# A change to a kernel

A Trainium2 kernel in raw Bass. Each change is traced through the code before it is run; then its result is given, and at the end why.

## The inputs

From the reference program:

~~~python
kernel_name = 'mk_seq_postln_d1_jaxref_r4_90f761'
_drawn_inputs = setup_inputs
def setup_inputs(seed: int=0):
    np.random.seed(seed)
    _w = jnp.asarray
    def _L0_attn_setup():
        import jax, jax.numpy as jnp
        import numpy as np
        NUM_HEADS = 16
        ATT_WINDOW = 128
        GLOBAL_SIZE = 64
        key = jax.random.key(seed)
        ks = jax.random.split(key, 10)
        B, S, HID = (1, 512, 256)
        w = lambda k: jax.random.normal(k, (HID, HID), jnp.float32) * 0.02
        b = lambda k: jax.random.normal(k, (HID,), jnp.float32) * 0.02
        return {'x': jax.random.normal(ks[0], (B, S, HID), jnp.float32), 'wq': w(ks[1]), 'bq': b(ks[2]), 'wk': w(ks[3]), 'bk': b(ks[4]), 'wv': w(ks[5]), 'bv': b(ks[6]), 'wo': w(ks[7]), 'bo': b(ks[8])}
    _L0_attn_in = _L0_attn_setup()
    def _L0_ffn_setup():
        import jax, jax.numpy as jnp
        import numpy as np
        B, T, D, E, H = (8, 512, 256, 8, 64)
        LN_EPS = 1e-05
        key = jax.random.key(seed)
        ks = jax.random.split(key, 4)
        return {'x': jax.random.normal(ks[0], (B, T, D), dtype=jnp.float32), 'Wg': jax.random.normal(ks[1], (E, D), dtype=jnp.float32) * 0.02, 'ln_scale': jnp.ones((E, D), dtype=jnp.float32), 'ln_bias': jnp.zeros((E, D), dtype=jnp.float32), 'W1': jax.random.normal(ks[2], (E, D, H), dtype=jnp.float32) * 0.02, 'b1': jnp.zeros((E, H), dtype=jnp.float32), 'W2': jax.random.normal(ks[3], (E, H, D), dtype=jnp.float32) * 0.02, 'b2': jnp.zeros((E, D), dtype=jnp.float32)}
    _L0_ffn_in = _L0_ffn_setup()
    _d = {'L0_attn_x': _L0_attn_in['x'], 'L0_attn_wq': _L0_attn_in['wq'], 'L0_attn_bq': _L0_attn_in['bq'], 'L0_attn_wk': _L0_attn_in['wk'], 'L0_attn_bk': _L0_attn_in['bk'], 'L0_attn_wv': _L0_attn_in['wv'], 'L0_attn_bv': _L0_attn_in['bv'], 'L0_attn_wo': _L0_attn_in['wo'], 'L0_attn_bo': _L0_attn_in['bo'], 'L0_ffn_Wg': _L0_ffn_in['Wg'], 'L0_ffn_ln_scale': _L0_ffn_in['ln_scale'], 'L0_ffn_ln_bias': _L0_ffn_in['ln_bias'], 'L0_ffn_W1': _L0_ffn_in['W1'], 'L0_ffn_b1': _L0_ffn_in['b1'], 'L0_ffn_W2': _L0_ffn_in['W2'], 'L0_ffn_b2': _L0_ffn_in['b2']}
    _x0 = _d['L0_attn_x']
    _d['L0_attn_x'] = jax.random.normal(jax.random.fold_in(jax.random.key(seed), 1), (2, 2048, 256), dtype=_x0.dtype)
    del _x0
    return _d
def setup_inputs(seed=0):
    import zlib
    import numpy as np
    out = dict(_drawn_inputs(seed))
    spreads = {'L0_ffn_ln_scale': (1.0, 0.6),
     'L0_ffn_ln_bias': (0.0, 2.0),
     'L0_ffn_b1': (0.0, 0.8),
     'L0_ffn_b2': (0.0, 0.1)}
    factors = {'L0_attn_wq': 8.0,
     'L0_attn_bq': 8.0,
     'L0_attn_wk': 8.0,
     'L0_attn_bk': 40.745,
     'L0_attn_wv': 8.0,
     'L0_attn_bv': 4.929,
     'L0_attn_wo': 5.678,
     'L0_attn_bo': 5.328}
    for name, (base, spread) in spreads.items():
        noise = np.random.default_rng([zlib.crc32(name.encode()), seed]).standard_normal(out[name].shape)
        drawn = base * np.exp(spread * noise) if base else spread * noise
        out[name] = jnp.asarray(drawn.astype(out[name].dtype))
    for name, factor in factors.items():
        out[name] = (out[name] * factor).astype(out[name].dtype)
    return out
~~~

## The kernel

This version passes the check below. Parts that the changes do not touch are left out, as marked.

~~~python
import concourse.bass as bass
from concourse import mybir
from contextlib import ExitStack
def windowed_attention_then_top1_experts(
    nc: bass.Bass,
    x_dram: bass.AP,
    wq_dram: bass.AP,
    bq_dram: bass.AP,
    wk_dram: bass.AP,
    bk_dram: bass.AP,
    wv_dram: bass.AP,
    bv_dram: bass.AP,
# ... lines 13 to 22 left out
):
# ... lines 24 to 30 left out
    P = 128
    B, S, HID = x_dram.shape
    HEADS = 16
    DH = HID // HEADS
# ... lines 35 to 38 left out
    NW = B * S // WINDOW
    WPB = S // WINDOW
    KC = HID // P
    UNITS = 4
    HPU = HEADS // UNITS
    VP = 32
    VA = DH + 1
    NV = HEADS * VA
    EXW = NV + HEADS
    SCALE = float(DH) ** -0.5
# ... lines 49 to 62 left out
    with ctx:
        def sb(name, shape, dt=fp32):
            return ctx.enter_context(nc.sbuf_tensor(name, shape, dt))
        def sem(name):
            return ctx.enter_context(nc.semaphore(name))
        with ExitStack() as first:
            w_raw = first.enter_context(nc.sbuf_tensor("w_raw", [P, 4, KC, HID], fp32))
            shifted = first.enter_context(nc.sbuf_tensor("shifted", [P, UNITS, HPU * P], fp32))
            probs = first.enter_context(nc.sbuf_tensor("probs", [P, UNITS, HPU * P], fp32))
# ... lines 72 to 75 left out
        wT = sb("wT", [P, 4, KC, HID])
# ... lines 77 to 79 left out
        ident = sb("ident", [P, P])
# ... lines 81 to 89 left out
        zero_w = sb("zero_w", [P, P])
# ... lines 91 to 94 left out
        xgT = sb("xgT", [P, KC, P])
        qg = sb("qg", [P, KC, 2, P])
        kg = sb("kg", [P, KC, P])
        vg = sb("vg", [P, HEADS * VP])
        pg = sb("pg", [P, UNITS, HPU * P])
        mg_raw = sb("mg_raw", [P, HEADS])
        g_row = sb("g_row", [P, EXW])
        table = sb("table", [P, NW * EXW])
        xsum = sb("xsum", [P, B, WPB // 2 * HID])
        xsumT = sb("xsumT", [P, B, KC, P])
        v_all = sb("v_all", [P, B * NV])
# ... lines 106 to 110 left out
        pvT = sb("pvT_t", [P, 512])
# ... lines 112 to 116 left out
        rest = sb("rest_t", [P, 2, NV])
        gl = sb("gl_t", [P, NV])
        num = sb("num_t", [P, 2, NV])
# ... lines 120 to 134 left out
        vecT = sb("vecT", [P, KC, NVEC])
# ... lines 136 to 151 left out
        xhT = xsum[:, 0, :].rearrange("p (b c n) -> p b c n", b=2, c=KC)
# ... lines 153 to 155 left out
        hit = sb("hit", [P, TG, EXPERTS])
        onehot = sb("onehot", [P, TG, 3, EXPERTS], bf16)
        ohT = sb("ohT", [3 * EXPERTS, 2, GT], bf16)
        hT = xsum[:, 1, :].rearrange("p (f n) -> p f n", f=FC)
        hm = table[:, 0:4096].rearrange("p (b f n) -> p b f n", b=2, f=FC)
        ysum = table[:, 4096:6144].rearrange("p (b t n) -> p b t n", b=2, t=TG)
        ystat = sb("ystat", [P, 2, TG, 2])
        yrs = sb("yrs", [P, 2, TG])
        yout = table[:, 6144:8192].rearrange("p (b t n) -> p b t n", b=2, t=TG)
        yvar = sb("yvar", [P, TG])
        ytmp = sb("ytmp", [P, TG])
        scratch = nc.dram_tensor("global_sums", (P, EXW), fp32, kind="Internal").ap()
        ps = ctx.enter_context(nc.psum_tensor("ps", [P, 8, 512], fp32))
        ps_score = [ps[:, 0, :], ps[:, 1, :]]
        ps_dT = [ps[:, 2, :], ps[:, 3, :]]
        ps_xq = ps[:, 4, :]
# ... lines 172 to 177 stand in the diff
            return slice(32 * u, 32 * u + 32)
        def by_head(ap):
            return ap.rearrange("p (c u a) -> p u c a", c=KC, u=UNITS)
        def heads_of(u):
            return [(c, a, 8 * c + 2 * u + a) for c in range(KC) for a in range(2)]
        def keys(ap):
            return ap.rearrange("p (c a j) -> p c a j", c=KC, a=2)
        def wide(ap):
            return ap.rearrange("p (h e) -> p h e", e=VA)
        def padded(ap):
            return ap.rearrange("p (h e) -> p h e", e=VP)
        def row(ap, w, width):
            return ap[:, bass.ds(w * width, width)]
        def need(eng, s, count):
            if not isinstance(count, int) or count > 0:
                eng.wait_ge(s, count)
        ld_xg, ld_bo, ld_gate, ld_w1, ld_w2, ld_b = (
            sem(n) for n in ("ld_xg", "ld_bo", "ld_gate", "ld_w1", "ld_w2", "ld_b"))
        ld_w = [sem(f"ld_proj{i}") for i in range(4)]
        ld_x = [sem(f"ld_x{i}") for i in range(8)]
        pool_const = sem("pool_const")
        dve_const = sem("dve_const")
        consts_ready = sem("consts_ready")
        table_zero = sem("table_zero")
        wT_in_psum = sem("wT_in_psum")
        wqk_ready = sem("wqk_ready")
        wvo_ready = sem("wvo_ready")
        vecT_in_psum = sem("vecT_in_psum")
        vecT_ready = sem("vecT_ready")
        xgT_in_psum = sem("xgT_in_psum")
# ... lines 208 to 214 stand in the diff
        b1_in_psum = sem("b1_in_psum")
        gs_in_psum = sem("gs_in_psum")
        gs_scaled = sem("gs_scaled")
        gs_max = sem("gs_max")
        gs_shifted = sem("gs_shifted")
        gT_in_psum = sem("gT_in_psum")
        g_probs = sem("g_probs")
        g_pv = sem("g_pv")
        g_pvT_ready = sem("g_pvT_ready")
        g_sums_in_psum = sem("g_sums_in_psum")
        g_sums_ready = sem("g_sums_ready")
        g_stored = sem("g_stored")
        guards_in_table = sem("guards_in_table")
        sums_in_table = sem("sums_in_table")
        pool_step = sem("pool_step")
        xsumT_in_psum = sem("xsumT_in_psum")
        xsumT_ready = sem("xsumT_ready")
        vall_in_psum = sem("vall_in_psum")
        vall_ready = sem("vall_ready")
# ... lines 234 to 298 left out
        WQ, WK, WV, WO = range(4)
# ... lines 300 to 325 left out
        def _(sp):
# ... lines 327 to 350 left out
            sp.wait_ge(gs_max, 2 * UNITS)
            sp.dma_start(scratch[:, NV:EXW], g_row[:, NV:EXW]).then_inc(g_stored, 16)
            sp.wait_ge(g_stored, 16)
            sp.wait_ge(table_zero, 1)
            sp.dma_start(to_table[:, :, NV:EXW], by_window[:, :, NV:EXW]).then_inc(guards_in_table, 16)
            sp.wait_ge(g_sums_ready, 1)
            sp.dma_start(scratch[:, 0:NV], g_row[:, 0:NV]).then_inc(g_stored, 16)
            sp.wait_ge(g_stored, 32)
            sp.dma_start(to_table[:, :, 0:NV], by_window[:, :, 0:NV]).then_inc(sums_in_table, 16)
# ... lines 360 to 377 left out
        def _(pool):
            pool.memset(zeros16[:], 0.0).then_inc(pool_const, 1)
            pool.memset(ident[:], 0.0).then_inc(pool_const, 1)
# ... lines 381 to 383 left out
            for m in (ident, ident_b):
# ... lines 385 to 393 left out
            pool.memset(vg[:], 0.0).then_inc(pool_const, 1)
            pool.wait_ge(pool_const, 12)
            pool.memset(padded(va[:].rearrange("p b n -> p (b n)"))[:, :, DH:VA], 1.0).then_inc(pool_const, 1)
            pool.memset(padded(vg[:])[:, :, DH:VA], 1.0).then_inc(pool_const, 1)
            pool.memset(table[:], 0.0).then_inc(table_zero, 1)
            for b in range(B):
# ... lines 400 to 403 left out
                pool.tensor_tensor(xsum[:, b, 0:n], rows[:, base:base + n], rows[:, base + n:base + 2 * n],
                                   ALU.add).then_inc(pool_step, 1)
                k = 1
                while n > HID:
                    n //= 2
                    pool.wait_ge(pool_step, 4 * b + k)
                    done = pool.tensor_tensor(xsum[:, b, 0:n], xsum[:, b, 0:n], xsum[:, b, n:2 * n], ALU.add)
                    done.then_inc(pool_step, 1)
# ... lines 412 to 418 left out
            def step(t, p, steady=False):
# ... lines 420 to 426 left out
                if prev:
# ... lines 428 to 432 left out
                    r = wide(rest[:, 1 - p, :])
                    pool.tensor_tensor(r, r, e[:, 0:HEADS].unsqueeze(2).broadcast_to([P, HEADS, VA]),
                                       ALU.mult).then_inc(rest_step, 1)
                    pool.tensor_tensor(wide(gl[:]), wide(table[:, bass.ds((t - 1) * EXW, NV)]),
                                       e[:, HEADS:2 * HEADS].unsqueeze(2).broadcast_to([P, HEADS, VA]),
# ... lines 438 to 442 left out
                if pp:
                    if not steady and t == 2:
                        pool.wait_ge(out_bias_ready, 1)
# ... lines 446 to 453 left out
                if cur:
# ... lines 455 to 458 left out
                    pool.tensor_tensor(e_arg[:, p, HEADS:2 * HEADS], table[:, bass.ds(t * EXW + NV, HEADS)],
                                       guard[:, p, :], ALU.subtract).then_inc(e_arg_ready, 1)
                if prev:
                    need(pool, aT_in_psum, t - 2)
                    pool.wait_ge(rden_ready, t)
                    pool.tensor_tensor(attn[:, 1 - p, :].rearrange("p (h e) -> p h e", e=DH),
                                       wide(num[:, 1 - p, :])[:, :, 0:DH],
                                       rden[:, 1 - p, :].unsqueeze(2).broadcast_to([P, HEADS, DH]),
# ... lines 467 to 492 left out
        def _(act):
            for i, src in enumerate((wg_dram, ln_scale_dram, ln_bias_dram)):
                act.dma_start(vec_rows[EXPERTS * i:EXPERTS * (i + 1), :], src).then_inc(ld_gate, 16)
            for i, src in enumerate((bq_dram, bk_dram, bv_dram)):
                act.dma_start(vec_rows[3 * EXPERTS + i:3 * EXPERTS + i + 1, :],
                              src.rearrange("(a n) -> a n", a=1)).then_inc(ld_gate, 16)
            act.dma_start(b1_rows[:], b1_dram.rearrange("(c e) h -> c (e h)", e=EPC)).then_inc(ld_gate, 16)
            act.wait_ge(pool_const, 1)
            act.activation(e_val[:, 0, 0:HEADS], zeros16[:], ACT.Exp)
            def copy(dst, src):
                return act.activation(dst, src, ACT.Copy)
            act.wait_ge(xgT_in_psum, 1)
            copy(xgT[:].rearrange("p c n -> p (c n)"), ps[:, 5, 0:HID]).then_inc(xgT_ready, 1)
            act.wait_ge(vecT_in_psum, 1)
            copy(b1[:], ps[:, 4, KC * NVEC:KC * NVEC + FC])
            copy(vecT[:].rearrange("p c n -> p (c n)"), ps[:, 4, 0:KC * NVEC]).then_inc(vecT_ready, 1)
# ... lines 509 to 520 stand in the diff
                    act.activation(xh[:, j, :], row(rows, w, HID), ACT.Copy, scale=rs2[:, bass.ds(w, 1)]).then_inc(xh_ready, 1)
            def evacuate(n, p, pair, more):
                need(act, zT_in_psum, n - 1)
                need(act, low_ready, 2 * (n - 1))
                act.wait_ge(xhT_in_psum, 2 * n + pair + 1)
                act.activation(xhT[:, p, :, pair * 2 * P:(pair + 1) * 2 * P].rearrange("p c (t n) -> p t c n", t=2),
                               group_banks(n)[pair].rearrange("p (t c n) -> p t c n", t=2, c=KC), ACT.Copy).then_inc(xhT_ready, 1)
                if more:
                    scale_rows(n + 1, pair)
            def keep_logits(n):
                need(act, z_in_psum, n)
                act.wait_ge(zT_in_psum, n + 1)
                copy(zT[:], group_banks(n)[2][:, 0:P]).then_inc(zT_ready, 1)
            def keep_onehot(n, p):
                need(act, y_in_psum, 4 * (n - 1))
                act.wait_ge(ohT_in_psum, n + 1)
                act.activation(ohT[:, p, :], group_banks(n)[2][0:3 * EXPERTS, 2 * P:2 * P + GT // 2].bitcast(bf16),
                               ACT.Copy).then_inc(ohT_ready, 1)
            def step(t, p, steady=False):
                nxt, cur, prev, pp = (live(t + k, steady) for k in (1, 0, -1, -2))
                def exp(w, u):
# ... lines 542 to 544 left out
                    act.activation(probs[:, u, :], ps_dT[u % 2], ACT.Exp).then_inc(probs_ready, 1)
# ... lines 546 to 552 left out
                if nxt:
                    need(act, kv_in_psum, t)
                    act.wait_ge(xT_in_psum, t + 2)
                    copy(xT[:, 1 - p, :, :].rearrange("p c n -> p (c n)"), ps_xq[:, 0:HID]).then_inc(xT_ready, 1)
                if prev:
                    exp(t - 1, 3)
                if not steady and t == NW:
                    evacuate(0, 0, 1, True)
                if pp:
                    need(act, o_in_psum, t - 3)
                    act.wait_ge(aT_in_psum, t - 1)
                    copy(aT[:, p, :, :].rearrange("p c n -> p (c n)"), ps_rao[:, 0:HID]).then_inc(aT_ready, 1)
                if nxt:
                    need(act, scores_in_psum, 4 * t)
                    act.wait_ge(kv_in_psum, t + 2)
                    for c in range(KC):
                        last = act.activation(kT[:, 1 - p, c, :], ps_kv[:, c * P:(c + 1) * P], ACT.Identity,
                                              bias=bk_col[:, c:c + 1])
                    last.then_inc(k_ready, 1)
                if cur:
                    exp(t, 0)
                if prev:
                    need(act, sums_in_psum, t - 1)
                    act.wait_ge(pv_in_psum, 4 * t)
                    copy(pvT[:], ps_pv).then_inc(pvT_ready, 1)
                if not steady and t == NW:
                    keep_logits(0)
                if not steady and t == NW - 1:
                    for k in kept:
                        act.wait_ge(k, 16 * (EARLY // 2))
                    act.wait_ge(ln_ready, 1)
                    for pair in range(2):
                        scale_rows(0, pair)
                if not steady and t == NW + 1:
                    keep_onehot(0, 0)
                if nxt:
                    need(act, pv_in_psum, 4 * t)
                    copy(padded(va[:, 1 - p, :])[:, :, 0:DH],
# ... lines 591 to 611 stand in the diff
                for c in range(FC):
                    if cur:
                        need(act, hm_ready, 4 * n + c - 3)
                        act.wait_ge(h_in_psum, 4 * n + c + 1)
                        act.activation(hT[:, c, :], ps[:, c % 2, :], ACT.Gelu, bias=b1s[:, c:c + 1]).then_inc(h_ready, 1)
                    if nxt and c < 2:
                        evacuate(n + 1, 1 - p, c, live_group(n + 2, steady))
                    if nxt and c == 2:
                        keep_logits(n + 1)
                if nxt:
                    keep_onehot(n + 1, 1 - p)
                if not steady and n == 1:
                    for k in kept:
                        act.wait_ge(k, 16 * (NW // 2))
                    act.wait_ge(ln_ready, 2)
            act.wait_ge(ffn_w_ready, 1)
            expert_steps(act, step)
        @block.vector
        def _(dve):
# ... lines 631 to 636 left out
            dve.tensor_scalar(pbits[:, 0:1], pid[:], DH, None, ALU.bitwise_and)
# ... lines 638 to 644 left out
            link(dve.tensor_scalar(q_scale[:, 1, :], pvals[:, 0:1].broadcast_to([P, P]), float(DH), SCALE, ALU.is_equal, ALU.mult))
            for b in range(B):
# ... lines 647 to 650 left out
            for i in (WQ, WK):
                if i == WK:
                    link(dve.memset(zero_w[:], 1.0))
                    link(dve.scalar_tensor_tensor(zero_w[:, 0:P:STRIDE], zero_w[:, 0:P:STRIDE], is_glob[:],
                                                  zero_w[:, 0:P:STRIDE], ALU.subtract, ALU.mult))
                dve.wait_ge(wT_in_psum, i + 1)
                dve.tensor_copy(wT[:, i, :, :].rearrange("p c n -> p (c n)"), ps[:, i, :]).then_inc(wqk_ready, 1)
            dve.tensor_scalar(neg_zero_w[:], zero_w[:], -1.0, None, ALU.mult)
            dve.tensor_scalar(cut_cols[:].rearrange("p h g -> p (h g)"), is_glob[:].broadcast_to([P, HPU * GPW]), CUT, None, ALU.mult)
            for b in range(B):
                dve.tensor_scalar(wide(v_all[:, b * NV:(b + 1) * NV])[:, :, DH], is_glob[:].broadcast_to([P, HEADS]),
# ... lines 662 to 665 left out
            dve.wait_ge(vecT_ready, 1)
# ... lines 667 to 671 left out
            for c in range(KC):
                last = dve.scalar_tensor_tensor(qg[:, c, :, :], ps[:, 6, c * P:(c + 1) * P].unsqueeze(1).broadcast_to([P, 2, P]),
# ... lines 674 to 677 left out
            def scale(u):
                dve.wait_ge(gs_in_psum, u + 1)
                for b in range(B):
                    factor = g_factor[b * GLOBALS:(b + 1) * GLOBALS, b * GLOBALS:(b + 1) * GLOBALS]
                    last = dve.tensor_tensor(in_batch(b, dg[:, u, :]), in_batch(b, ps[:, u, :]),
                                             factor.unsqueeze(1).unsqueeze(1).broadcast_to([GLOBALS, KC, 2, GLOBALS]), ALU.mult)
                last.then_inc(gs_scaled, 1)
            def maximum(u):
                dve.wait_ge(gs_scaled, u + 1)
                for b in range(B):
# ... lines 688 to 690 left out
            def subtract(u):
                dve.wait_ge(gs_max, 2 * UNITS)
                for b in range(B):
                    last = dve.tensor_tensor(in_batch(b, dg[:, u, :]), in_batch(b, dg[:, u, :]),
                                             by_head(g_row[b * GLOBALS:(b + 1) * GLOBALS, NV:EXW])[:, u].unsqueeze(3)
# ... lines 696 to 709 left out
            def factors(first, end, k0, k1):
# ... lines 711 to 713 left out
                for k in range(k0, k1):
                    if k == 0:
                        dve.wait_ge(moments_ready, end)
                        last = dve.tensor_scalar(nx[:, part], var, EPS, None, ALU.add)
                    else:
                        dve.wait_ge(ln_step, (0 if first == 0 else FACTOR_STEPS - 1) + k)
                    if 1 <= k <= n:
                        last = newton_of(k - 1, nx[:, part], r, nt[:, part])
                    if k == n + 1:
                        last = dve.tensor_tensor(var1[:, part], r, r, ALU.mult)
                    if k == n + 2:
                        last = dve.tensor_tensor(var1[:, part], var1[:, part], var, ALU.mult)
                    if k == n + 3:
                        last = dve.tensor_scalar(var1[:, part], var1[:, part], EPS, None, ALU.add)
                    if n + 4 <= k < FACTOR_STEPS - 1:
                        last = newton_of(k - n - 4, var1[:, part], rs2[:, part], nt[:, part])
# ... lines 730 to 735 stand in the diff
                need(dve, low_ready, 2 * (n - 1))
                dve.wait_ge(xhT_ready, 2 * n + pair + 1)
                dve.tensor_copy(xh_part[0][:, p, :, half], xhT[:, p, :, half]).then_inc(high_ready, 1)
            ROUTE_STEPS = 5
            def route(k, n):
                z = group_banks(n)[2][:, P:2 * P].rearrange("p (t e) -> p t e", e=VP)[:, :, 0:EXPERTS]
                dve.wait_ge(z_in_psum, n + 1) if k == 0 else dve.wait_ge(route_step, 4 * n + k)
                if k == 0:
                    dve.tensor_reduce(zmax[:, 0, :], z, op=ALU.max, axis=AX.X).then_inc(route_step, 1)
                if k == 1:
                    dve.tensor_tensor(hit[:], z, zmax[:, 0, :].unsqueeze(2).broadcast_to([P, TG, EXPERTS]),
                                      ALU.is_equal).then_inc(route_step, 1)
                if k == 2:
                    dve.tensor_tensor(hit[:], hit[:], rank[:].unsqueeze(1).broadcast_to([P, TG, EXPERTS]),
                                      ALU.mult).then_inc(route_step, 1)
                if k == 3:
# ... lines 752 to 757 left out
            for u in range(UNITS):
                if u + 1 < UNITS:
                    scale(u + 1)
                maximum(u)
            dve.wait_ge(gs_max, UNITS)
            dve.tensor_scalar(g_row[:, NV:EXW], mg_raw[:], 0.0, None, ALU.max).then_inc(gs_max, UNITS)
            for u in range(UNITS):
                subtract(u)
            def step(t, p, steady=False):
# ... lines 767 to 771 left out
                def bound(u):
# ... lines 773 to 775 left out
                    dve.tensor_tensor(by_head(guard[:, p, :])[:, u], by_head(row_max[:, p, :])[:, u],
                                      by_head(table[:, bass.ds(t * EXW + NV, HEADS)])[:, u], ALU.max).then_inc(guard_ready, 1)
# ... lines 778 to 792 left out
                if cur:
# ... lines 794 to 796 left out
                    dve.tensor_tensor(rest[:, p, :], ps_rao[:, 0:NV], v_all[:, bass.ds(t // WPB * NV, NV)],
# ... lines 798 to 833 left out
                if prev:
# ... lines 835 to 839 left out
                    sums = ps_pv.rearrange("p (u c a e) -> p c u a e", u=UNITS, c=KC, a=2)
                    for c in range(KC):
                        half = slice(c * NV // KC, (c + 1) * NV // KC)
                        view = num[:, 1 - p, half].rearrange("p (u a e) -> p u a e", u=UNITS, a=2)
                        last = dve.tensor_tensor(view, sums[:, c, :, :, 0:VA],
                                                 rest[:, 1 - p, half].rearrange("p (u a e) -> p u a e", u=UNITS, a=2), ALU.add)
                    last.then_inc(num_ready, 1)
                elif pp:
                    dve.wait_ge(bn_ready, t - 1)
                if pp:
                    dve.bn_aggr(mean_var[:, p, :], bn6[:, 0, :]).then_inc(stats_ready, 1)
                if prev:
                    if pp:
                        dve.wait_ge(stats_ready, t - 1)
                    dve.wait_ge(num_ready, t)
                    dve.reciprocal(rden[:, 1 - p, :], wide(num[:, 1 - p, :])[:, :, DH]).then_inc(rden_ready, 1)
                elif pp:
# ... lines 857 to 862 stand in the diff
                    for k in range(ROUTE_STEPS):
                        route(k, 0)
            dve.wait_ge(ld_w1, 16 * KC)
            for c in range(KC):
                last = dve.tensor_tensor(w1s[:, c, :].rearrange("p (e h) -> p e h", h=EH), w1[:, c, :, :],
                                         vecT[:, c, EXPERTS:2 * EXPERTS].unsqueeze(2).broadcast_to([P, EXPERTS, EH]), ALU.mult)
            link(last)
            high, low = w1_part
            link(dve.tensor_copy(high[:], w1s[:]))
            dve.tensor_tensor(low[:], w1s[:], high[:].bitcast(fp32), ALU.subtract)
            step(-1, 1)
            dve.wait_ge(ld_b, 48)
            dve.tensor_scalar(b2_sel[:, 0:1], pvals[:, 1:2], 1.5, None, ALU.is_le)
            dve.tensor_scalar(b2_sel[:, 2:3], pvals[:, 1:2], 3.5, None, ALU.is_ge)
            link(dve.tensor_copy(b2_h[:, 0, :], b2_f[:]))
            link(dve.tensor_tensor(b2_t[:, 0, :], b2_f[:], b2_h[:, 0, :], ALU.subtract))
            link(dve.tensor_copy(b2_h[:, 1, :], b2_t[:, 0, :]))
            link(dve.tensor_tensor(b2_t[:, 1, :], b2_t[:, 0, :], b2_h[:, 1, :], ALU.subtract))
            link(dve.tensor_tensor(b2_sel[:, 1:2], b2_sel[:, 0:1], b2_sel[:, 2:3], ALU.add))
            link(dve.tensor_scalar(b2_sel[:, 1:2], b2_sel[:, 1:2], -1.0, 1.0, ALU.mult, ALU.add))
            rs = slice(0, 3 * EXPERTS)
# ... lines 884 to 897 stand in the diff
                dve.wait_ge(k, 16 * (EARLY // 2))
            dve.wait_ge(b1_in_psum, 1)
            for k in range(EPC):
                part = slice(k * EH, (k + 1) * EH)
                last = dve.tensor_tensor(b1s[part, :], ps[part, 0, k:EPC * FC:EPC], b1[part, :], ALU.add)
            last.then_inc(ffn_w_ready, 1)
            def step(n, p, steady=False):
                nxt, cur, prev, pp = (live_group(n + k, steady) for k in (1, 0, -1, -2))
                y = yrs[:, p, :]
                def newton(k):
                    at = NEWTON_STEPS * (n - 2)
                    if k == 0:
                        dve.wait_ge(ystat_ready, n - 1)
                        last = dve.tensor_scalar(yvar[:], ystat[:, p, :, 1], EPS, None, ALU.add)
                    else:
                        dve.wait_ge(y_newton, at + k)
# ... lines 914 to 922 left out
                def finish(j):
# ... lines 924 to 927 left out
                    dve.scalar_tensor_tensor(ysum[:, 1 - p, j, :], row(rows, w, HID), rs1[:, bass.ds(w, 1)],
                                             ps[:, 4 + j % 2, 0:HID], ALU.mult, ALU.add).then_inc(ysum_ready, 1)
# ... lines 930 to 932 left out
                for c in range(FC):
                    if cur:
# ... lines 935 to 937 left out
                        dve.tensor_tensor(hm[:, p, c, :], ps[:, 2 + c % 2, :], hT[:, c, :], ALU.mult).then_inc(hm_ready, 1)
# ... lines 939 to 969 left out
        def _(pe):
            mm = nc.tensor.matmul
            def product(out, lhsT, rhs):
                for c in range(KC):
                    last = mm(out, lhsT(c), rhs(c), start=(c == 0), stop=(c == KC - 1))
                return last
            pe.wait_ge(pool_const, 6)
            pe.wait_ge(ld_xg, 16)
            for c in range(KC):
                last = nc.tensor.transpose(ps[:, 5, c * P:(c + 1) * P], xg[:, c * P:(c + 1) * P], ident[:])
            last.then_inc(xgT_in_psum, 1)
            for i in range(4):
                pe.wait_ge(ld_w[i], 16)
                for oc in range(KC):
                    for ic in range(KC):
                        last = nc.tensor.transpose(ps[:, i, ic * HID + oc * P:ic * HID + (oc + 1) * P],
                                                   w_raw[:, i, oc, ic * P:(ic + 1) * P], ident[:])
                last.then_inc(wT_in_psum, 1)
            pe.wait_ge(ld_gate, 112)
            for c in range(KC):
                last = nc.tensor.transpose(ps[:, 4, c * NVEC:(c + 1) * NVEC],
                                           vec_rows[:, c * P:(c + 1) * P], ident[0:NVEC, 0:NVEC])
            last = nc.tensor.transpose(ps[:, 4, KC * NVEC:KC * NVEC + FC], b1_rows[:], ident[0:FC, 0:FC])
            last.then_inc(vecT_in_psum, 1)
            pe.wait_ge(xgT_ready, 1)
            pe.wait_ge(wqk_ready, 1)
            for o in range(KC):
                last = product(ps[:, 6, o * P:(o + 1) * P], lambda c: wT[:, WQ, c, o * P:(o + 1) * P], lambda c: xgT[:, c, :])
# ... lines 998 to 1006 stand in the diff
                mm(ps_rao[:, 0:NV], neg_zero_w[:], padded(va[:, 1 - p, :])[:, :, 0:VA], start=True, stop=True).then_inc(r_in_psum, 1)
            def turn_rows(n, pair):
                need(pe, xhT_ready, 2 * n + pair)
                pe.wait_ge(xh_ready, 4 * n + 2 * pair + 2)
                for j in range(2):
                    for k in range(KC):
                        last = nc.tensor.transpose(group_banks(n)[pair][:, (j * KC + k) * P:(j * KC + k + 1) * P],
                                                   xh[:, 2 * pair + j, k * P:(k + 1) * P], ident[:])
                last.then_inc(xhT_in_psum, 1)
            def logits(n, p):
                pe.wait_ge(xhT_ready, 2 * n + 2)
                need(pe, ohT_ready, n)
                for k in range(KC):
                    for j in range(TG):
                        last = mm(group_banks(n)[2][quad(j), 0:P], gate[:, k, :], xhT[:, p, k, j * P:(j + 1) * P],
                                  start=(k == 0), stop=(k == KC - 1), tile_position=(0, 32 * j))
                last.then_inc(zT_in_psum, 1)
            def turn_logits(n):
                pe.wait_ge(zT_ready, n + 1)
                nc.tensor.transpose(group_banks(n)[2][:, P:2 * P], zT[:], ident[:]).then_inc(z_in_psum, 1)
# ... lines 1027 to 1032 left out
            def step(t, p, steady=False):
                nxt, cur, prev, pp = (live(t + k, steady) for k in (1, 0, -1, -2))
                def scores(u):
# ... lines 1036 to 1040 left out
                    for i, (c, a, _) in enumerate(heads_of(u)):
                        last = mm(ps_score[u % 2][:, i * P:(i + 1) * P], qm[quad(u), p, c, a, :], kT[quad(u), p, c, :],
                                  start=True, stop=True)
                    last.then_inc(scores_in_psum, 1)
                def turn(w, u):
                    g = 4 * w + u
                    need(pe, probs_ready, g - 1)
                    pe.wait_ge(cut_ready, g + 1)
                    for i in range(HPU):
                        last = nc.tensor.transpose(ps_dT[u % 2][:, i * P:(i + 1) * P], shifted[:, u, i * P:(i + 1) * P], ident[:])
                    last.then_inc(dT_in_psum, 1)
                def weigh(w, u, pw):
                    pe.wait_ge(probs_ready, 4 * w + u + 1)
                    if u == 0:
                        need(pe, num_ready, w)
                    for i, (_, _, h) in enumerate(heads_of(u)):
                        last = mm(ps_pv[quad(i), u * P:(u + 1) * P], va[:, pw, h * VP:(h + 1) * VP],
                                  probs[:, u, i * P:(i + 1) * P], start=True, stop=True, tile_position=(0, 32 * i))
                    last.then_inc(pv_in_psum, 1)
                if cur:
                    scores(0)
                if prev:
                    turn(t - 1, 2)
# ... lines 1064 to 1070 stand in the diff
                    pe.wait_ge(xs_ready[1 - p], 16 * ((t + 1) // 2 + 1))
                    for c in range(KC):
                        last = nc.tensor.transpose(ps_xq[:, c * P:(c + 1) * P], xs[:, 1 - p, c * P:(c + 1) * P], ident[:])
                    last.then_inc(xT_in_psum, 1)
                if cur:
                    scores(1)
                if prev:
                    turn(t - 1, 3)
                    if not steady and t == NW:
                        turn_rows(0, 1)
                    weigh(t - 1, 1, 1 - p)
                if pp:
                    if cur:
                        pe.wait_ge(rest_ready, t + 1)
                    pe.wait_ge(attn_ready, t - 1)
                    for c in range(KC):
                        last = nc.tensor.transpose(ps_rao[:, c * P:(c + 1) * P], attn[:, p, c * P:(c + 1) * P], ident[:])
                    last.then_inc(aT_in_psum, 1)
                if not steady and t == NW + 1:
                    pe.wait_ge(ld_w1, 16 * KC)
                    for f in range(FC):
                        last = product(ps[:, 0, f * EPC:(f + 1) * EPC],
                                       lambda c: w1[:, c, f * EPC:(f + 1) * EPC, :].rearrange("p e h -> p (e h)"),
                                       lambda c: vecT[:, c, 2 * EXPERTS + f * EPC:2 * EXPERTS + (f + 1) * EPC])
                    last.then_inc(b1_in_psum, 1)
                    turn_onehot(0)
                if nxt:
                    pe.wait_ge(xT_ready, t + 2)
                    for o in range(KC):
                        last = product(ps_xq[:, HID + o * P:HID + (o + 1) * P], lambda c: wT[:, WQ, c, o * P:(o + 1) * P],
                                       lambda c: xT[:, 1 - p, c, :])
                    last.then_inc(q_in_psum, 1)
                    need(pe, v_ready, t + 1)
                    for o in range(KC):
                        product(ps_kv[:, o * P:(o + 1) * P], lambda c: wT[:, WK, c, o * P:(o + 1) * P],
                                lambda c: xT[:, 1 - p, c, :])
                    product(ps_kv[:, HID:2 * HID], lambda c: xT[:, 1 - p, c, :], lambda c: wT[:, WV, c, :]).then_inc(kv_in_psum, 1)
# ... lines 1108 to 1114 stand in the diff
                    weigh(t - 1, 3, 1 - p)
                if not steady and t == NW:
                    logits(0, 0)
                if pp:
                    pe.wait_ge(aT_ready, t - 1)
                    product(ps_rao[:, 0:HID], lambda c: aT[:, p, c, :], lambda c: wT[:, WO, c, :]).then_inc(o_in_psum, 1)
                if cur:
                    scores(3)
                    turn(t, 1)
                if prev:
                    pe.wait_ge(pvT_ready, t)
                    for i in range(UNITS):
                        last = nc.tensor.transpose(ps_pv[:, i * P:(i + 1) * P], pvT[:, i * P:(i + 1) * P], ident[:])
                    last.then_inc(sums_in_psum, 1)
                if not steady and t == NW:
# ... lines 1130 to 1148 stand in the diff
                    last = mm(ps_pv[quad(i), u * P:(u + 1) * P], vg[:, h * VP:(h + 1) * VP], pg[:, u, i * P:(i + 1) * P],
# ... lines 1150 to 1171 stand in the diff
            def step(n, p, steady=False):
                nxt, cur, prev = (live_group(n + k, steady) for k in (1, 0, -1))
                for c in range(FC):
                    if cur:
                        if c == 0:
                            if not steady and n == 0:
                                pe.wait_ge(ffn_w_ready, 1)
                            pe.wait_ge(high_ready, 2 * n + 2)
                            pe.wait_ge(low_ready, 2 * n + 2)
                        need(pe, h_ready, 4 * n + c - 1)
                        terms = [(k, a, b) for k in range(KC) for a, b in ((0, 0), (1, 0), (0, 1))]
                        for i, (k, a, b) in enumerate(terms):
                            last = mm(ps[:, c % 2, :], w1_part[a][:, k, c * P:(c + 1) * P],
                                      xh_part[b][:, p, k, :], start=(i == 0), stop=(i == len(terms) - 1))
                        last.then_inc(h_in_psum, 1)
                        if c == 0:
                            pe.wait_ge(ohT_ready, n + 1)
                        need(pe, hm_ready, 4 * n + c - 1)
                        mm(ps[:, 2 + c % 2, :], pick[:, c, :], ohT[:, p, :], start=True, stop=True).then_inc(mask_in_psum, 1)
# ... lines 1191 to 1198 left out
                    if prev:
# ... lines 1200 to 1203 left out
                        y = ps[:, 4 + c % 2, 0:HID]
                        for f in range(FC):
                            mm(y, hm[:, 1 - p, f, c * P:(c + 1) * P], w2[:, f, :], start=(f == 0), stop=False)
                        mm(y, ohT[:, 1 - p, c * P:(c + 1) * P], b2_stack[:], start=False, stop=True).then_inc(y_in_psum, 1)
# ... lines 1208 to 1232 left out
~~~

## The check

Each version is built for the chip and then run in the instruction-level simulator with its race detector on. The run must end, and the outputs must be finite and agree with the reference within bounds. A version can fail by a data race, a semaphore race, a deadlock, NaN or inf, wrong values, a read of memory that it has not written, or a refusal by the build. The simulator fills memory that was never written with NaN and refuses most reads of bytes that still belong to an earlier tile.

## Change 1, to the kernel above

~~~diff
--- before.py
+++ after.py
@@ -172,6 +172,8 @@
         ps_kv = ps[:, 5, :]
         ps_rao = ps[:, 6, :]
         ps_pv = ps[:, 7, :]
+        def batch_bank(b):
+            return ps_dT[0] if b == 0 else ps_pv
         def group_banks(n):
             return (ps[:, 0, :], ps[:, 1, :], ps[:, 4, :]) if isinstance(n, int) and n == 0 else (ps[:, 6, :], ps[:, 6, :], ps[:, 7, :])
         def quad(u):
@@ -208,7 +210,8 @@
         xgT_ready = sem("xgT_ready")
         qg_in_psum = sem("qg_in_psum")
         qg_ready = sem("qg_ready")
-        kvg_in_psum = sem("kvg_in_psum")
+        kg_in_psum = sem("kg_in_psum")
+        vg_in_psum = sem("vg_in_psum")
         kvg_ready = sem("kvg_ready")
         bias_in_psum = sem("bias_in_psum")
         out_bias_ready = sem("out_bias_ready")
@@ -509,12 +512,17 @@
             for i in (WV, WO):
                 act.wait_ge(wT_in_psum, i + 1)
                 copy(wT[:, i, :, :].rearrange("p c n -> p (c n)"), ps[:, i, :]).then_inc(wvo_ready, 1)
-            act.wait_ge(kvg_in_psum, 1)
+            act.wait_ge(kg_in_psum, 1)
+            act.wait_ge(vecT_ready, 1)
             act.wait_ge(pool_const, 14)
             for c in range(KC):
                 last = act.activation(kg[:, c, :], ps[:, 7, c * P:(c + 1) * P], ACT.Identity, bias=bk_col[:, c:c + 1])
             last.then_inc(kvg_ready, 1)
-            copy(padded(vg[:])[:, :, 0:DH], ps[:, 7, HID:2 * HID].rearrange("p (h e) -> p h e", e=DH)).then_inc(kvg_ready, 1)
+            act.wait_ge(vg_in_psum, 1)
+            copy(padded(vg[:])[:, :, 0:DH], ps[:, 4, HID:2 * HID].rearrange("p (h e) -> p h e", e=DH)).then_inc(kvg_ready, 1)
+            def keep_xsumT(b):
+                act.wait_ge(xsumT_in_psum, b + 1)
+                copy(xsumT[:, b, :, :].rearrange("p c n -> p (c n)"), batch_bank(b)[:, 0:HID]).then_inc(xsumT_ready, 1)
             def scale_rows(n, pair):
                 for j in (2 * pair, 2 * pair + 1):
                     w = TG * n + j
@@ -591,21 +599,20 @@
                          ps_kv[:, HID:2 * HID].rearrange("p (h e) -> p h e", e=DH)).then_inc(v_ready, 1)
                 if cur:
                     exp(t, 1)
+                if not steady and t == 0:
+                    keep_xsumT(1)
             step(-1, 1)
             for u in range(UNITS):
                 act.wait_ge(gT_in_psum, u + 1)
                 act.activation(pg[:, u, :], ps[:, u, :], ACT.Exp).then_inc(g_probs, 1)
             act.wait_ge(g_pv, 1)
             copy(pvT[:], ps_pv).then_inc(g_pvT_ready, 1)
-            for b in range(B):
-                act.wait_ge(xsumT_in_psum, b + 1)
-                copy(xsumT[:, b, :, :].rearrange("p c n -> p (c n)"), ps[:, 2 + b, 0:HID]).then_inc(xsumT_ready, 1)
-                if b == 0:
-                    act.wait_ge(g_sums_in_psum, 1)
-                    for c in range(KC):
-                        last = copy(g_row[:, c * NV // KC:(c + 1) * NV // KC].rearrange("p (u a e) -> p u a e", u=UNITS, a=2),
-                                    ps_pv.rearrange("p (u c a e) -> p c u a e", u=UNITS, c=KC, a=2)[:, c, :, :, 0:VA])
-                    last.then_inc(g_sums_ready, 1)
+            keep_xsumT(0)
+            act.wait_ge(g_sums_in_psum, 1)
+            for c in range(KC):
+                last = copy(g_row[:, c * NV // KC:(c + 1) * NV // KC].rearrange("p (u a e) -> p u a e", u=UNITS, a=2),
+                            ps_pv.rearrange("p (u c a e) -> p c u a e", u=UNITS, c=KC, a=2)[:, c, :, :, 0:VA])
+            last.then_inc(g_sums_ready, 1)
             attention_steps(act, step, first=0)
             def step(n, p, steady=False):
                 nxt, cur, prev = (live_group(n + k, steady) for k in (1, 0, -1))
@@ -730,6 +737,10 @@
                     if k == FACTOR_STEPS - 1:
                         last = dve.tensor_tensor(rs2[:, part], r, rs2[:, part], ALU.mult)
                     last.then_inc(ln_ready if k == FACTOR_STEPS - 1 else ln_step, 1)
+            def keep_values(b):
+                dve.wait_ge(vall_in_psum, b + 1)
+                dve.tensor_copy(wide(v_all[:, b * NV:(b + 1) * NV])[:, :, 0:DH],
+                                batch_bank(b)[:, HID:2 * HID].rearrange("p (h e) -> p h e", e=DH)).then_inc(vall_ready, 1)
             def take_high(n, p, pair):
                 half = slice(pair * 2 * P, (pair + 1) * 2 * P)
                 need(dve, h_in_psum, 4 * (n - 1))
@@ -857,6 +868,8 @@
                     dve.wait_ge(stats_ready, t - 1)
                 if pp:
                     dve.tensor_copy(row(stats, t - 2, 2), mean_var[:, p, :]).then_inc(moments_ready, 1)
+                if not steady and t == 0:
+                    keep_values(1)
                 if not steady and t == NW:
                     for pair in range(2):
                         take_high(0, 0, pair)
@@ -884,14 +897,11 @@
             link(dve.tensor_scalar(b2_t[:, 2, :], b2_t[:, 1, :], b2_sel[rs, 2:3], None, ALU.mult))
             link(dve.scalar_tensor_tensor(b2_t[:, 0, :], b2_h[:, 1, :], b2_sel[rs, 1:2], b2_t[:, 2, :], ALU.mult, ALU.add))
             dve.scalar_tensor_tensor(b2_stack[:], b2_h[:, 0, :], b2_sel[rs, 0:1], b2_t[:, 0, :], ALU.mult, ALU.add)
-            for b in range(B):
-                dve.wait_ge(vall_in_psum, b + 1)
-                dve.tensor_copy(wide(v_all[:, b * NV:(b + 1) * NV])[:, :, 0:DH],
-                                ps[:, 2 + b, HID:2 * HID].rearrange("p (h e) -> p h e", e=DH)).then_inc(vall_ready, 1)
+            keep_values(0)
             dve.wait_ge(bias_in_psum, 1)
             dve.wait_ge(ld_bo, 16)
             dve.tensor_tensor(out_bias[:], ps_pv[:, 0:HID], bo_wide[:], ALU.add).then_inc(out_bias_ready, 1)
-            dve.wait_ge(vall_ready, B)
+            dve.wait_ge(vall_ready, 1)
             dve.wait_ge(guards_in_table, 16)
             attention_steps(dve, step, first=0)
             for k in kept:
@@ -998,9 +1008,18 @@
             last.then_inc(qg_in_psum, 1)
             pe.wait_ge(wqk_ready, 2)
             for o in range(KC):
-                product(ps[:, 7, o * P:(o + 1) * P], lambda c: wT[:, WK, c, o * P:(o + 1) * P], lambda c: xgT[:, c, :])
+                last = product(ps[:, 7, o * P:(o + 1) * P], lambda c: wT[:, WK, c, o * P:(o + 1) * P], lambda c: xgT[:, c, :])
+            last.then_inc(kg_in_psum, 1)
             pe.wait_ge(wvo_ready, 2)
-            product(ps[:, 7, HID:2 * HID], lambda c: xgT[:, c, :], lambda c: wT[:, WV, c, :]).then_inc(kvg_in_psum, 1)
+            product(ps[:, 4, HID:2 * HID], lambda c: xgT[:, c, :], lambda c: wT[:, WV, c, :]).then_inc(vg_in_psum, 1)
+            def sum_rows(b):
+                pe.wait_ge(pool_step, 4 * (b + 1))
+                for c in range(KC):
+                    last = mm(batch_bank(b)[:, c * P:(c + 1) * P], xsum[:, b, c * P:(c + 1) * P], zero_w[:], start=True, stop=True)
+                last.then_inc(xsumT_in_psum, 1)
+            def sum_values(b):
+                pe.wait_ge(xsumT_ready, b + 1)
+                product(batch_bank(b)[:, HID:2 * HID], lambda c: xsumT[:, b, c, :], lambda c: wT[:, WV, c, :]).then_inc(vall_in_psum, 1)
             def window_sums(t, p):
                 need(pe, residual_ready, t - 1)
                 pe.wait_ge(v_ready, t + 2)
@@ -1064,7 +1083,8 @@
                     if not steady and t == NW:
                         turn_rows(0, 0)
                     if not steady and t == 1:
-                        pe.wait_ge(out_bias_ready, 1)
+                        sum_values(1)
+                        pe.wait_ge(vall_ready, B)
                     weigh(t - 1, 0, 1 - p)
                 if nxt:
                     need(pe, q_ready, t + 1)
@@ -1108,7 +1128,7 @@
                 if cur:
                     scores(2)
                     if not steady and t == 0:
-                        pe.wait_ge(vall_ready, B)
+                        pe.wait_ge(vall_ready, 1)
                     turn(t, 0)
                 if prev:
                     weigh(t - 1, 2, 1 - p)
@@ -1130,19 +1150,22 @@
                     turn_logits(0)
                 if nxt and (steady or t >= 0):
                     window_sums(t, p)
+                if not steady and t == 0:
+                    pe.wait_ge(out_bias_ready, 1)
+                    sum_rows(1)
             pe.wait_ge(qg_ready, 1)
             pe.wait_ge(kvg_ready, 1)
             for u in range(UNITS):
                 for i, (c, a, _) in enumerate(heads_of(u)):
                     last = mm(ps[:, u, i * P:(i + 1) * P], qg[quad(u), c, a, :], kg[quad(u), c, :], start=True, stop=True)
                 last.then_inc(gs_in_psum, 1)
+            pe.wait_ge(kvg_ready, 2)
             step(-1, 1)
             for u in range(UNITS):
                 pe.wait_ge(gs_shifted, u + 1)
                 for i in range(HPU):
                     last = nc.tensor.transpose(ps[:, u, i * P:(i + 1) * P], dg[:, u, i * P:(i + 1) * P], ident[:])
                 last.then_inc(gT_in_psum, 1)
-            pe.wait_ge(kvg_ready, 2)
             for u in range(UNITS):
                 pe.wait_ge(g_probs, u + 1)
                 for i, (_, _, h) in enumerate(heads_of(u)):
@@ -1150,22 +1173,15 @@
                               start=True, stop=True, tile_position=(0, 32 * i))
             last.then_inc(g_pv, 1)
             window_sums(-1, 1)
-            for b in range(B):
-                pe.wait_ge(pool_step, 4 * (b + 1))
-                for c in range(KC):
-                    last = mm(ps[:, 2 + b, c * P:(c + 1) * P], xsum[:, b, c * P:(c + 1) * P], zero_w[:], start=True, stop=True)
-                last.then_inc(xsumT_in_psum, 1)
-                if b == 0:
-                    pe.wait_ge(g_pvT_ready, 1)
-                    for i in range(UNITS):
-                        last = nc.tensor.transpose(ps_pv[:, i * P:(i + 1) * P], pvT[:, i * P:(i + 1) * P], ident[:])
-                    last.then_inc(g_sums_in_psum, 1)
+            sum_rows(0)
+            pe.wait_ge(g_pvT_ready, 1)
+            for i in range(UNITS):
+                last = nc.tensor.transpose(ps_pv[:, i * P:(i + 1) * P], pvT[:, i * P:(i + 1) * P], ident[:])
+            last.then_inc(g_sums_in_psum, 1)
+            sum_values(0)
             pe.wait_ge(consts_ready, 1)
             pe.wait_ge(g_sums_ready, 1)
             product(ps_pv[:, 0:HID], lambda c: bv_wide[:, c, :], lambda c: wT[:, WO, c, :]).then_inc(bias_in_psum, 1)
-            for b in range(B):
-                pe.wait_ge(xsumT_ready, b + 1)
-                product(ps[:, 2 + b, HID:2 * HID], lambda c: xsumT[:, b, c, :], lambda c: wT[:, WV, c, :]).then_inc(vall_in_psum, 1)
             attention_steps(pe, step, first=0)
             pe.wait_ge(residual_ready, NW)
             pe.wait_ge(ld_w2, 16)
~~~

### Trace

**Step 1. The diff in order.**
- `batch_bank(b)` is new: bank 2 for batch 0, bank 7 (`ps_pv`) for batch 1. It was bank 2+b.
- `kvg_in_psum` is split into `kg_in_psum` and `vg_in_psum`.
- ACT: waits `kg_in_psum`, then its own `vecT_ready`; the vg copy reads bank 4, columns 256:512. `keep_xsumT` is new.
- ACT step: `keep_xsumT(1)` ends step 0. The prologue keeps batch 0 only.
- DVE: `keep_values` is new; batch 1 is taken at the end of step 0; the prologue waits `vall_ready` 1, not 2.
- PE prologue: kg signals alone, vg goes to bank 4, `sum_rows` and `sum_values` are new.
- PE step 1: `sum_values(1)` and a wait for `vall_ready` 2 stand before `weigh(0, 0)`, replacing the `out_bias_ready` wait there. PE step 0: the wait before `turn(0, 0)` drops to 1; the end gains `out_bias_ready` and `sum_rows(1)`.
- PE: `kvg_ready` 2 moves ahead of `step(-1, 1)`.

**Step 2. vg in bank 4.** NVEC is 27 from the row layout (24+3), so `vecT` and `b1` use columns 0:58 of bank 4. The vg product uses 256:512, the same bank, so the ACT readers must be finished. PE waits `wvo_ready` 2, and both ACT copies behind it follow the b1 and vecT copies on the same queue. The Trainium skill's PSUM page calls the ScalarE queue strict FIFO, so those reads precede the second `wvo_ready`.

The next write to bank 4 is the `ps_xq` transpose in `step(-1, 1)`. Between the two, PE writes only banks 0 to 3 for the global scores. The moved `pe.wait_ge(kvg_ready, 2)` now stands directly before `step(-1, 1)`, after ACT's read of columns 256:512.

Could that wait form a cycle? ACT's vg copy needs only `vg_in_psum`, `pool_const` 14 and its earlier work, and it precedes ACT's own `step(-1, 1)`. There is none.

**Step 3. kg earlier than before.** `kg_in_psum` now follows `wqk_ready` 2 and says nothing of ACT's vecT write. `bk_col` has its definition left out. Were it a view of `vecT`, a same-engine read after write needs a semaphore, and `act.wait_ge(vecT_ready, 1)` supplies it. Bank 7 columns 0:256 are next written by the global `weigh`, behind `kvg_ready` 1 and 2. The vg tile's zero and one columns are covered by `pool_const` 14, still waited before.

**Step 4. Batch 0.** Bank 2 last held `gT` of unit 2. ACT's exp signals `g_probs`, and PE has waited to 4 before `sum_rows(0)`. PE then writes columns 0:256; ACT copies (`xsumT_ready` 1); PE writes 256:512 in `sum_values(0)` behind that count; DVE copies (`vall_ready` 1). PE's `turn(0, 0)` rewrites bank 2 behind `vall_ready` 1, which implies ACT's read as well.

Between them PE waits `g_pvT_ready`, which ACT gives before `keep_xsumT(0)`, and `keep_xsumT(0)` needs only `sum_rows(0)`, issued before that wait. `turn(0, 1)` writes bank 3, last read by the exp of unit 3, known finished by `g_probs` 4.

**Step 5. Batch 1 in bank 7.** The bias product writes `ps_pv[:, 0:HID]`; DVE reads it and raises `out_bias_ready`. At the end of PE step 0 that is waited, and `sum_rows(1)` writes columns 0:256 after `pool_step` 8. Step 0 has `prev` false, so no `weigh` and no transpose of pvT touches bank 7.

ACT reads (`xsumT_ready` 2), PE writes 256:512, DVE reads (`vall_ready` 2), and only then does `weigh(0, 0)` write the bank. Each change of engine has a wait between. Each half of the bank is a closed group by the time another `start` clears the bits: `sum_rows` writes have start and stop each, and `sum_values` runs its two terms together.

**Step 6. Does ACT block itself?** At the end of step 0 it waits `xsumT_in_psum` 2. PE must first complete step 0: `xT_ready` 2, `k_ready` 1, `v_ready` 2 are all raised by ACT earlier in step 0 or before. `turn(0, 0)` and `turn(0, 1)` ask `probs_ready` -1 and 0, no wait. `out_bias_ready` is raised by DVE before its attention steps. No printed need points at ACT's step 1.

**Step 7. Does DVE block itself?** At the end of step 0 it waits `vall_in_psum` 2, which PE raises in step 1 after `scores(0)` of window 1 and `turn(0, 2)`. These need:
- `turn(0, 2)`: `probs_ready` 1, from ACT's `exp(0, 0)` in step 0, before its added copy; and `cut_ready` 3.
- `xsumT_ready` 2: ACT step 0, Step 6.
- `scores(0)`: waits in lines left out, presumably window 1's q and k and a free score bank.

If the cut of unit 2 in window 0 waited for DVE's step 1, DVE would wait for PE and PE for DVE. The producing lines (Pool's, 421 to 424) are left out. The printed part shows `bound(u)` indexing only `t` and `p`, and Pool's `e_arg` for `t` reading the whole `guard[:, p, :]` in its step t, so all four bounds of a window belong to its own step. That fits cuts in the same step but does not prove it. The question remains open, with no printed evidence of a cycle.

**Step 8. The lowered DVE wait.** `rest` reads `v_all` at `t // WPB * NV`, WPB being 16. Windows 0 and 1 read batch 0, covered by `vall_ready` 1. Batch 1 is first read at t=16. FIFO alone would not make the same-engine write visible: the VectorE page says a following read can be stale. Here PE waits `vall_ready` 2 in step 1 before `weigh` and raises `pv_in_psum` and `sums_in_psum` after it; the DVE sums of window 0 must follow those, so window 16 is far behind. The exact DVE waits are left out, but the count chain runs through PE each window.

**Step 9. Remaining places.** `xsum` is reused as `xhT` and `hT`; batch 1's half becomes `hT`, written only in the expert phase, whereas PE reads it at step 0. `xsumT` and `v_all` show no alias. `out_bias` still reaches Pool through its own wait at t == 2. The removed PE wait at t=1 was for bank 7 and is satisfied one step sooner. The new operands are ordinary: ScalarE and VectorE read fp32 PSUM and write SBUF, each output fits one bank, and the new helpers are defined before their calls.

**Step 10. Weighing.** No unordered access appears in the printed lines. The riskiest new access is batch 1's use of bank 7, closed on one side by `pe.wait_ge(out_bias_ready, 1)` and on the other by `pe.wait_ge(vall_ready, B)` before `weigh(0, 0)`. The remaining danger is the cycle of Step 7, possible if the unit 2 cut waits for DVE's next step. The forecast is a pass, with a deadlock as the next candidate.

Verdict before the run: it passes the check (chance of passing: 77 in 100).

### Result

The version passed the check.

## Why change 1 passed

A near version failed with a data race:

~~~text
RaceCondition: Single-core race (core 0)
READ(vecT) without proper synchronization with prior op WRITE(vecT) which is Activation instruction #11, but this READ is only synchronized with Activation instructions through #9.
Prior Instruction I-631 : ACT Activation out=[dt.float32@vecT_set:[[54, 128], [1, 54]]] in=[dt.float32@ps_set+2048:[[4096, 128], [1, 54]], 0, 1, 0] func=ActivationFunctionType.Copy  update:S[vecT_ready]++1
Current Instruction I-638 : ACT Activation wait:S[pool_const]>=14 out=[dt.float32@kg_set:[[256, 128], [1, 128]]] in=[dt.float32@ps_set+3584:[[4096, 128], [1, 128]], dt.float32@vecT_set+25:[[54, 128], [27, 1]], 1, 0] func=ActivationFunctionType.Identity 
~~~

From that version to this one:

~~~diff
--- before.py
+++ after.py
@@ -514,4 +514,5 @@
                 copy(wT[:, i, :, :].rearrange("p c n -> p (c n)"), ps[:, i, :]).then_inc(wvo_ready, 1)
             act.wait_ge(kg_in_psum, 1)
+            act.wait_ge(vecT_ready, 1)
             act.wait_ge(pool_const, 14)
             for c in range(KC):
@@ -583,6 +584,4 @@
                     act.wait_ge(pv_in_psum, 4 * t)
                     copy(pvT[:], ps_pv).then_inc(pvT_ready, 1)
-                if not steady and t == 0:
-                    keep_xsumT(1)
                 if not steady and t == NW:
                     keep_logits(0)
@@ -601,4 +600,6 @@
                 if cur:
                     exp(t, 1)
+                if not steady and t == 0:
+                    keep_xsumT(1)
             step(-1, 1)
             for u in range(UNITS):
@@ -1159,4 +1160,5 @@
                     last = mm(ps[:, u, i * P:(i + 1) * P], qg[quad(u), c, a, :], kg[quad(u), c, :], start=True, stop=True)
                 last.then_inc(gs_in_psum, 1)
+            pe.wait_ge(kvg_ready, 2)
             step(-1, 1)
             for u in range(UNITS):
@@ -1165,5 +1167,4 @@
                     last = nc.tensor.transpose(ps[:, u, i * P:(i + 1) * P], dg[:, u, i * P:(i + 1) * P], ident[:])
                 last.then_inc(gT_in_psum, 1)
-            pe.wait_ge(kvg_ready, 2)
             for u in range(UNITS):
                 pe.wait_ge(g_probs, u + 1)
~~~

The place most easily broken is the kg evacuation. Its bias `bk_col` is column 25 of `vecT` (`vecT_set+25` in the message), and `vecT` is written by ACT itself. Before the change ACT waited on `kvg_in_psum`; the new `kg_in_psum` comes after PE's `wqk_ready` 2 and carries nothing about ACT's copies after the one that raised `xgT_ready`.

The near version, lacking one wait, failed there: I-638 reads `vecT` written by I-631, both on ACT, and "this READ is only synchronized with Activation instructions through #9", while the write is #11. I-631 raises `vecT_ready`, so `act.wait_ge(vecT_ready, 1)` before the activation orders the pair. The rule, from the message and from the Bass rule that same-engine waits are often required, is that queue order does not make a ScalarE or VectorE write visible to that same engine; the VectorE page reports the same for a ScalarE accumulator output used as the next op's `scale`.

The other new accesses hold too. Bank 7 for batch 1 lies between `pe.wait_ge(out_bias_ready, 1)` and `pe.wait_ge(vall_ready, B)`. The moved `pe.wait_ge(kvg_ready, 2)` keeps `step(-1, 1)` off bank 4 until ACT has read vg. The near version also differs in that wait and in the place of `keep_xsumT(1)`; its message reports neither.

On a chip. No chip run of this version is shown, and a pass in the simulator leaves that open.

The trace in hindsight. The forecast was right. Step 3 decided it: it named `act.wait_ge(vecT_ready, 1)` as the line that supplies the needed wait, on the supposition that `bk_col` is a view of `vecT`; the message confirms that with `vecT_set+25`. Step 2's NVEC of 27 also agrees with the message, 54 being KC times 27.

Step 2 takes completion from "strict FIFO" on ScalarE, which speaks of queue order; the pass does not show that argument to be the one that orders the bank 4 reads. Step 7 rested on left-out lines and left a cycle open; the pass settles that there is none. Step 8's later DVE waits were also left out; the pass shows no race there.

To carry over. When a combined completion semaphore is split so that a reader starts earlier, list every operand of that reader, its bias included, and check that a wait still covers each producer, even one on the same engine.
